# A change to a kernel

A Trainium2 kernel in raw Bass. Each change is traced through the code before it is run; then its result is given, and at the end why.

## The inputs

From the reference program:

~~~python
kernel_name = 'mk_prb_d2_jaxref_r8_62faa0'
~~~

The reference program's inputs, by name, type and shape:

~~~text
L0_attn_encoding: float32 [4, 1024, 128]
L0_attn_R: float32 [128, 128]
L0_ffn_gate_w: float32 [16, 128]
L0_ffn_w_gate: float32 [16, 128, 64]
L0_ffn_w_up: float32 [16, 128, 64]
L0_ffn_w_down: float32 [16, 64, 128]
L0_ffn_ws_gate: float32 [128, 64]
L0_ffn_ws_up: float32 [128, 64]
L0_ffn_ws_down: float32 [64, 128]
L1_attn_w_q: float32 [128, 128]
L1_attn_s_q: float32 []
L1_attn_b_q: float32 [128]
L1_attn_w_k: float32 [128, 128]
L1_attn_s_k: float32 []
L1_attn_b_k: float32 [128]
L1_attn_w_v: float32 [128, 128]
L1_attn_s_v: float32 []
L1_attn_b_v: float32 [128]
L1_attn_w_o: float32 [128, 128]
L1_attn_s_o: float32 []
L1_attn_b_o: float32 [128]
L1_ffn_g1: float32 [128]
L1_ffn_g2: float32 [128]
L1_ffn_w_down: float32 [128, 64]
L1_ffn_wq: float32 [64, 64]
L1_ffn_wk: float32 [64, 64]
L1_ffn_wv: float32 [64, 64]
L1_ffn_w_up: float32 [64, 128]
L1_ffn_router_w: float32 [128, 8]
L1_ffn_w1: float32 [8, 128, 256]
L1_ffn_w2: float32 [8, 256, 128]
L1_ffn_w3: float32 [8, 128, 256]
~~~

## The kernel

This version passes the check below. Parts that the changes do not touch are left out, as marked.

~~~python
from contextlib import ExitStack
import numpy as np
import concourse.bass as bass
from concourse import mybir
F32 = mybir.dt.float32
BF16 = mybir.dt.bfloat16
I32 = mybir.dt.int32
ALU = mybir.AluOpType
ACT = mybir.ActivationFunctionType
AX_X = mybir.AxisListType.X
P = 128
B, S, D = 4, 1024, 128
T = S // P
HALF = 512
HEADS = 16
PARTS = 3
SLOTS = PARTS + 1
HD = 8
HDC = 4
DIMS = (HD, HDC)
GH = 4
GROUPS = HEADS // GH
PER = 2 * GROUPS
CW = P // GH
MR = GH * PARTS
PAIRED, REST = PARTS * PARTS - 1, 2
ROWS, ROWS_REST = PAIRED * HD, REST * HD
ROWSC = PARTS * SLOTS * HDC
RING = 3
E0, M0 = 16, 64
E1, M1 = 8, 256
L = 64
C0 = (E0 + 1) * M0 // P + 1
C1 = E1 * M1 // P
CHUNKS = (C0, C1)
# ... lines 36 to 42 stand in the diff
SORT_GROUPS = (BLOCKS + FOUR - 1) // FOUR
SLOTS_1 = BLOCKS * P
STEP1 = 2 * P
SPREADS = 4
EPS = 1e-5
ROUTE_SCALE = 2.5
ROUTE_EPS = 1e-20
NEG = -1e30
THETA = 10000.0
SCALES = float(1.0 / np.sqrt(np.float32(HD))), float(1.0 / np.sqrt(np.float32(HDC)))
def constants():
    i = np.arange(P)
    mask_q = np.where(i[None, :] <= i[:, None], 0.0, NEG)
    swapped = lambda m: np.concatenate([m[P // 2:], m[:P // 2]])
    before = (i[:, None] < i[None, :]).astype(np.float32)
    cb = np.concatenate([np.eye(P), mask_q, swapped(mask_q), mask_q.T, swapped(mask_q.T), before, np.ones((P, P))], axis=1)
    pos = (np.arange(T)[None, :] * P + i[:, None]).astype(np.float32)
    inv = (np.float32(1.0) / np.float32(THETA) ** (np.arange(0, 4, 2, dtype=np.float32) / np.float32(4))).astype(np.float32)
    ang = (pos[:, :, None] * inv[None, None, :]).astype(np.float32)
    rev0 = np.tile(E0 - np.arange(E0), (P, 1))
    rev1 = np.tile(E1 - np.arange(E1), (P, 1))
    firsts = np.tile(P * np.arange(BLOCKS), (P, 1))
    cf = np.concatenate([np.eye(P), np.cos(ang).reshape(P, -1), np.sin(ang).reshape(P, -1), rev0, rev1, firsts], axis=1)
    return cb, np.ascontiguousarray(cf.astype(np.float32))
class Steps:
    def __init__(self, eng, sem):
        self.eng, self.sem, self.n = eng, sem, 0
    def done(self, ins):
        ins.then_inc(self.sem, 1)
        self.n += 1
    def wait(self):
        self.eng.wait_ge(self.sem, self.n)
def pieces_of(kind):
    if kind == 0:
        return [((j, j + 1), t, lo, lo + HALF) for j in range(0, GH, 2) for t in range(T) for lo in range(0, S, HALF)]
    return [((j, j + 1), t, lo, min((t + 1) * P, lo + HALF)) for j in range(0, GH, 2) for t in range(T) for lo in range(0, (t + 1) * P, HALF)]
def quads_of(kind):
    return [(half, kc, max(kc * P, half * HALF) if kind else half * HALF, (half + 1) * HALF)
            for half in range(2) for kc in range(T) if not (kind and kc * P >= (half + 1) * HALF)]
def units_of(kind, q):
    half, kc, lo, hi = QUADS[kind][q]
    return [(0, 2), (1, 3)] if kind and hi - lo <= HALF // 2 else [(j,) for j in range(GH)]
PIECES = [pieces_of(kind) for kind in (0, 1)]
QUADS = [quads_of(kind) for kind in (0, 1)]
kind_of = lambda G: G % PER // GROUPS
batch_of = lambda G: G // PER
NG = B * PER
QUAD0 = np.concatenate([[0], np.cumsum([len(QUADS[kind_of(G)]) for G in range(NG)])]).tolist()
PAIRS = (2, 3)
LAT, BACK = 0.2, 0.07
CHANGE, ISSUE = 0.093, 0.03
ACT_TAIL, DVE_TAIL = 0.12, 0.08
WIDTH, EVEN = 100, 0.15
POOL_FOR = (1,)
SILU_FOR = (1, 2, 3)
def in_rows(what, G):
    return kind_of(G) == 1 or what == "piece"
def unit_share(G):
    return 0.5 if in_rows("unit", G) else 1.0
def pass_time(cols):
    return cols * 0.422e-3
def unit_times(G, q, j):
    half, kc, lo, hi = QUADS[kind_of(G)][q]
    many = len(units_of(kind_of(G), q)[j])
    return many * (pass_time(hi - lo) + (0.08 if kind_of(G) and lo == kc * P else 0.0)), 0.067 + many * (hi - lo) * 0.8e-3
def values_parts(kind, q):
    half, kc, lo, hi = QUADS[kind][q]
    middle = (lo + hi) // 2
    return [(lo, middle), (middle, hi)] if kind and hi - lo > HALF // 2 else [(lo, hi)]
def values_time(kind, q, part):
    lo, hi = values_parts(kind, q)[part]
    return (hi - lo) * 1.7e-3
def piece_times(kind, i):
    heads, t, lo, hi = PIECES[kind][i]
    return pass_time(hi - lo) + (0.16 if kind and hi == (t + 1) * P else 0.0), 0.07 + len(heads) * (hi - lo) * 1.045e-3
class Course:
    __slots__ = ("issue", "free", "mode", "act", "dve", "pool", "unit", "piece", "quad", "part", "taken", "exped",
                 "staged", "exp_end", "values_end", "ready", "loaded", "turning", "evacuating", "outgoing", "past", "step")
    def after(self, step):
        new = Course()
# ... lines 123 to 156 left out
        for n, (G, q, j) in enumerate(self.units):
            self.first_unit.setdefault(G, n)
        for n, (G, i) in enumerate(self.stream):
# ... lines 160 to 167 left out
        G, q = self.quads[n]
# ... lines 169 to 247 left out
        for G, at in [(G, at + 6.2) for G, at in c.turning] + [(G, at) for G, at in c.ready.items() if self.first_unit[G] >= c.unit]:
# ... lines 249 to 404 left out
for window, batches in SORT_IN.items():
# ... lines 406 to 420 left out
WINDOW_OF = {b: window for window, batches in SORT_IN.items() for b in batches}
# ... lines 422 to 430 left out
        engine, item, took, after, lands = self.ops[k]
# ... lines 432 to 466 left out
        self.after = [sorted(set(op[3])) for op in ops]
# ... lines 468 to 493 left out
def schedule():
# ... lines 495 to 524 left out
        out, before = [], [None] * 7
# ... lines 526 to 604 left out
    def sorted_mixture(w, b, freed, scattered):
        ringed, turned, gated, halved, backed, copied, downs, outs, stored = [], [], [], [], [], [], [], [], []
        ins = []
        def turn(g):
# ... lines 609 to 613 left out
            if g + 2 < SORT_GROUPS:
# ... lines 615 to 621 left out
        for i in range(BLOCKS):
# ... lines 623 to 635 left out
            if n == 1 and g + 1 < SORT_GROUPS:
                turn(g + 1)
        return copied[-1], outs[-1], stored[-1], gates_of[SORT_GROUPS - 1]
# ... lines 639 to 683 left out
    for b in range(B):
# ... lines 685 to 696 left out
        else:
# ... lines 698 to 704 left out
            for n in SORT_IN.get(b, ()):
# ... lines 706 to 731 left out
def build(nc, h):
    with ExitStack() as ctx:
        total = [0]
        def sb(name, cols, dt=F32):
            total[0] += cols * (2 if dt == BF16 else 4)
            return ctx.enter_context(nc.sbuf_tensor(name, [P, cols], dt))
# ... lines 738 to 872 left out
        sx_psum sx_ready sgate_psum sgate_taken shid_ready sback_psum sback_ready sdown_done sy_ready""".split()
# ... lines 874 to 879 left out
        block_stored = [ctx.enter_context(nc.semaphore(f"block_stored{n}")) for n in range(2)]
# ... lines 881 to 885 left out
        N_CLEAR = 2 * SORT_GROUPS
# ... lines 887 to 936 left out
        def sorted_ahead(b, which):
            return len(SORTED) if which else combined_before(b - 1)
        def combined_before(window):
            return len([b for b in SORTED if WINDOW_OF[b] < window])
        SORT_RING = []
        for i in range(BLOCKS):
# ... lines 943 to 945 left out
            if i % FOUR == 1 and i // FOUR + 1 < SORT_GROUPS:
# ... lines 947 to 949 left out
        def groups_stored(n, b, g):
            return 16 * (b * len(range(n, SORT_GROUPS, 2)) + len(range(n, g, 2)))
        @block.sync
        def _(sp):
# ... lines 954 to 977 left out
            def clear():
                for n in range(2):
                    for g in range(SORT_GROUPS):
# ... lines 981 to 1003 left out
            def stack_in(G):
                b, kind, g = batch_of(G), kind_of(G), G % GROUPS
# ... lines 1006 to 1068 left out
            def sort_in(b, g):
# ... lines 1070 to 1072 left out
                before = b * SORT_GROUPS + g
                if before >= 2:
                    sp.wait_ge(s["sx_psum"], before - 1 if g >= 2 else b * SORT_GROUPS)
                sp.dma_start(in_blocks(block_x[g % 2], g), block_rows(sorted_x[b % 2], g)).then_inc(block_loaded[g % 2], 16)
            def sort_out(b, g):
                sp.wait_ge(s["sy_ready"], b * SORT_GROUPS + g + 1)
# ... lines 1079 to 1081 left out
                sp.dma_start(block_rows(sorted_y[b % 2], g), in_blocks(block_y[g % 2], g)).then_inc(block_stored[g % 2], 16)
# ... lines 1083 to 1127 left out
        def _(pool):
# ... lines 1129 to 1137 left out
            def stage_v(G):
                b, kind, g = batch_of(G), kind_of(G), G % GROUPS
# ... lines 1140 to 1223 left out
            def scatter(b, t):
                if t == 0:
                    pool.wait_ge(s["cleared"], 16 * N_CLEAR)
                    if b >= 2:
                        for n in range(2):
                            pool.wait_ge(block_loaded[n], groups_stored(n, b - 1, 0))
# ... lines 1230 to 1243 left out
            def fetch(b, k):
                (G, q), (t, choice) = FETCH_AT[b, k], divmod(k, 2)
                pool.wait_ge(s["pv_done"], QUAD0[G] + q - 1)
                if k == 0:
                    for n in range(2):
                        pool.wait_ge(block_stored[n], groups_stored(n, b + 1, 0))
# ... lines 1250 to 1290 left out
        def _(dve):
# ... lines 1292 to 1477 left out
            def before(b, stage):
# ... lines 1479 to 1523 left out
                elif stage == "qk_c":
                    dve.wait_ge(s["qkc_psum"], b + 1)
                    if combined_before(b):
                        dve.wait_ge(s["mix_ready"], 2 * combined_before(b))
# ... lines 1528 to 1566 left out
            def outputs(r, G, half):
# ... lines 1568 to 1571 left out
                elif G % PER == 0 and half == 0:
                    dve.wait_ge(s["scattered"], 16 * 2 * T * batch_of(G))
# ... lines 1574 to 1670 left out
        def _(act):
# ... lines 1672 to 1676 left out
                    act.activation(var[:], var[:], ACT.Sqrt).then_inc(s["std0_ready"], 1)
                elif stage == "encode":
                    act.wait_ge(s["encr_psum"], b + 1)
                    if b:
                        act.wait_ge(s["hid_ready"], plan.tiles_then[b][2])
                        act.wait_ge(s["down_done"], plan.tiles_then[b][2])
                        act.wait_ge(s["pv_done"], QUAD0[PER * (b - 1)])
                    act.activation(encR_of(b), (ps[0] if b else FRONT_PS)[:], ACT.Copy).then_inc(s["encr_ready"], 1)
                elif stage.startswith("scores"):
                    t = int(stage[-1])
                    keys = (t + 1) * P
                    act.wait_ge(s["max0_ready"], b * T + t + 1)
                    if t >= 2:
                        act.wait_ge(s["o0_psum"], b * T + t - 1)
                    act.activation(p0_of(b, t)[:, 0:keys], tile_ps(b, t)[:, 0:keys], ACT.Exp, bias=nmax0[:, t:t + 1],
                                   accum_out=sum0[:, t:t + 1]).then_inc(s["p0_ready"], 1)
                elif stage.startswith("turn_p"):
                    t = int(stage[-1])
                    keys = (t + 1) * P
                    act.wait_ge(s["pt_psum"], b * T + t + 1)
                    act.activation(p0_of(b, t)[:, 0:keys], tile_ps(b, t)[:, 0:keys], ACT.Copy).then_inc(s["pt_ready"], 1)
            def front_logits(r, b):
                act.wait_ge(s["ring_used"], r + 1)
                act.activation(small[0][:, 0:T * E0], small[0][:, 0:T * E0], ACT.Exp, scale=-1.0).then_inc(s["e0_ready"], 1)
            def gate(b, which, n):
                k, m = plan.step0[b, which] + n, mixture_rows(which, n % CHUNKS[which])
                act.wait_ge(s["gate_psum"], k + 1)
                if k >= 2:
                    act.wait_ge(s["gu_ready"], k - 1)
                if by_tanh(b, which):
                    act.activation(sg[k % 2][0:m, :], bank(G_BANKS[n % 2])[0:m, :], ACT.Tanh, scale=0.5).then_inc(s["sg_ready"], 1)
                else:
                    act.activation(sg[k % 2][0:m, :], bank(G_BANKS[n % 2])[0:m, :], ACT.Silu).then_inc(s["sg_ready"], 1)
            def part_of(which, part, b):
                src = (q_val, k_val, q_val)[which]
                if part:
                    act.wait_ge(s["left_done"], 6 * b + (2 * part - 1, 2 * part, 4 + part)[which])
                if which < 2 and part == 1 and b + 1 < B:
                    act.wait_ge(s["routes_stored"], 16 * (routed_before(b + 1, 0) + 1))
                if (which, part) == (0, 0) and combined_before(b):
                    act.wait_ge(s["out_stored"], 16 * 2 * combined_before(b))
                act.activation(parts[(2 * part, 2 * part + 1, part)[which]], src[:], ACT.Copy).then_inc(s["part_done"], 1)
            def before(b, stage):
                if stage in ("moments", "var_c"):
                    var = norms[1][2] if stage == "moments" else var_c
                    n = 2 * b + (1 if stage == "moments" else 2)
                    act.wait_ge(s["var_ready"], n)
                    act.activation(var[:], var[:], ACT.Sqrt).then_inc(s["std_ready"], 1)
                elif stage == "turn":
                    for half in range(2):
                        tok = slice(half * HALF, (half + 1) * HALF)
                        act.wait_ge(s["tokT_psum"], 2 * b + half + 1)
                        act.activation(xnT[:, tok], XB[:, tok], ACT.Copy).then_inc(s["xnT_ready"], 1)
                elif stage == "k":
                    act.wait_ge(s["k_psum"], b + 1)
                    act.activation(k_val[:], XB[:], ACT.Identity, bias=bias_qk[:, 1:2], scale=scale4[:, 1:2]).then_inc(s["k_used"], 1)
                elif stage == "first_parts":
                    act.wait_ge(s["q_used"], b + 1)
                    part_of(0, 0, b)
                    act.wait_ge(s["k_used"], b + 1)
                    part_of(1, 0, b)
                elif stage == "c":
                    act.wait_ge(s["ct_psum"], b + 1)
                    if combined_before(b):
                        act.wait_ge(s["mix_ready"], 2 * combined_before(b))
                    act.activation(cT[0:L, :], XB[0:L, :], ACT.Copy).then_inc(s["ct_ready"], 1)
                elif stage in ("second_parts", "third_parts"):
                    part = 1 if stage == "second_parts" else 2
                    part_of(0, part, b)
                    part_of(1, part, b)
                elif stage == "turn_c":
                    act.wait_ge(s["tc_psum"], b + 1)
                    act.wait_ge(s["part_done"], 3 * PARTS * b + 2 * PARTS)
                    act.activation(q_val[:], XA[:], ACT.Copy).then_inc(s["tc_used"], 1)
                elif stage == "parts_c0":
                    act.wait_ge(s["tc_used"], b + 1)
                    act.wait_ge(s["parts_stored"], parts_done(b, 0))
                    part_of(2, 0, b)
                elif stage in ("parts_c1", "parts_c2"):
                    part_of(2, int(stage[-1]), b)
            def unit(u, G, q, n, together):
                if (q, n) == (0, 0) and G % PER == 0 and G:
                    for k in range(2):
                        act.wait_ge(block_stored[k], groups_stored(k, batch_of(G), 0))
                v, heads = QUAD0[G] + q, units_of(kind_of(G), q)[n]
                half, kc, lo, hi = QUADS[kind_of(G)][q]
                act.wait_ge(s["st_psum"], u + 1)
                if v >= 2:
                    act.wait_ge(s["pv_done"], v - 1)
                at = half * HALF
                to, src = p_slot(v, heads[0])[:, lo - at:hi - at], bank(UNIT_BANKS[u % 3])[:, 0:len(heads) * (hi - lo)]
                if len(heads) == 2:
                    to, src = p_all[:, v % 2, heads[0]::2, lo - at:hi - at], src.rearrange("p (n k) -> p n k", n=2)
                act.activation(to, src, ACT.Exp, scale=SCALES[kind_of(G)]).then_inc(s["p_ready"], 1)
            def turn_max_beside(u, G):
                act.wait_ge(s["st_psum"], u + 1)
                act.wait_ge(max_placed, 16 * GH * G)
                act.activation(mT[0:MR, :], bank(UNIT_BANKS[u % 3])[0:MR, :].bitcast(BF16), ACT.Copy).then_inc(s["p_ready"], 1)
            def evacuate(G, half):
                n, quads = 2 * G + half, QUADS[kind_of(G)]
                act.wait_ge(s["pv_done"], QUAD0[G] + len([q for q in quads if q[0] <= half]))
                if n >= 2:
                    act.wait_ge(s["ring_psum"], OUTPUTS[n - 2] + 1)
                act.activation(o_sb[half], bank(V_BANK), ACT.Copy).then_inc(s["o_evac"], 1)
            OUTPUTS = [how[0] for what, *how in items if what == "outputs"]
            def after(b, stage):
                if stage == "turn_c":
                    for half in range(2):
                        tok = slice(half * HALF, (half + 1) * HALF)
                        act.wait_ge(s["hct_psum"], 2 * b + half + 1)
                        act.activation(heads_cT[0:L, tok], XA[0:L, tok], ACT.Copy).then_inc(s["hct_ready"], 1)
                elif stage == "moments":
                    act.wait_ge(s["varp_ready"], b + 1)
                    act.activation(norms[2][2][:], norms[2][2][:], ACT.Sqrt).then_inc(s["stdp_ready"], 1)
                elif stage == "turn_t":
                    act.wait_ge(s["po_psum"], b + 1)
                    for half in range(2):
                        tok = slice(half * HALF, (half + 1) * HALF)
                        act.wait_ge(s["tt_psum"], 2 * b + half + 1)
                        act.activation(tT[:, tok], XA[:, tok], ACT.Copy).then_inc(s["tt_ready"], 1)
                elif stage == "shift":
                    act.wait_ge(s["shift1_ready"], b + 1)
                    act.activation(small[1][:, 0:T * E1], small[1][:, 0:T * E1], ACT.Exp).then_inc(s["e1_ready"], 1)
                elif stage == "turn_r" and b in SORTED:
                    act.wait_ge(s["rt_psum"], b + 1)
                    if b:
                        act.wait_ge(s["scattered"], 16 * 2 * T * b)
                    act.activation(ranks[:], XA[:, 0:2 * E1], ACT.Copy).then_inc(s["rt_ready"], 1)
                elif stage == "turn_r":
                    act.wait_ge(s["rt_psum"], b + 1)
                    act.wait_ge(s["routes_stored"], 16 * routed_before(b, 1))
                    act.activation(routeT[1][0:E1, :], XA[0:E1, :], ACT.Copy).then_inc(s["rt_ready"], 1)
                elif stage == "turn_h":
                    act.wait_ge(s["hot_psum"], b + 1)
                    act.activation(heads_outT[:], XA[:], ACT.Copy).then_inc(s["hot_ready"], 1)
            def sort_turn(b, g):
                n, k = g % 2, b * SORT_GROUPS + g
                act.wait_ge(s["sx_psum"], k + 1)
                if g >= 2:
                    act.wait_ge(s["sgate_psum"], b * BLOCKS + FOUR * (g - 1))
                elif b:
                    act.wait_ge(s["sgate_psum"], b * BLOCKS)
                if g == 0:
                    act.wait_ge(s["hid_ready"], dense_ahead(b))
                    act.wait_ge(s["gu_ready"], dense_ahead(b))
                    act.wait_ge(s["down_done"], dense_ahead(b))
                count = min(FOUR, BLOCKS - g * FOUR) * P
                act.activation(block_xT[n][:, 0:count], sort_bank("turn", g)[:, 0:count], ACT.Copy).then_inc(s["sx_ready"], 1)
            def sort_gate(b, i):
                n, k = i % 2, b * BLOCKS + i
                act.wait_ge(s["sgate_psum"], k + 1)
                if k >= 2:
                    act.wait_ge(s["sback_psum"], k - 1)
                at = sort_bank("gate", i)
                act.activation(block_hid[n], at[:, 0:STEP1], ACT.Silu)
                act.activation(block_up[n], at[:, STEP1:], ACT.Copy).then_inc(s["sgate_taken"], 1)
            def sort_back(b, i):
                n, k = i % 2, b * BLOCKS + i
                act.wait_ge(s["sback_psum"], k + 1)
                if k >= 2:
                    act.wait_ge(s["sdown_done"], k - 1)
                act.activation(block_hidT[n], sort_bank("gate", i)[:, 0:STEP1], ACT.Copy).then_inc(s["sback_ready"], 1)
            def sort_out(b, g):
                act.wait_ge(s["sdown_done"], b * BLOCKS + min(FOUR * (g + 1), BLOCKS))
                if groups_stored(g % 2, b, g):
                    act.wait_ge(block_stored[g % 2], groups_stored(g % 2, b, g))
                count = min(FOUR, BLOCKS - g * FOUR) * D
                act.activation(block_y[g % 2][:, 0:count], bank(Y_BANK)[:, 0:count], ACT.Copy).then_inc(s["sy_ready"], 1)
# ... lines 1845 to 1870 left out
        def _(pe):
# ... lines 1872 to 1996 left out
                    pe.wait_ge(s["gu_ready"], k)
                pe.matmul(bank(U_BANK)[0:m, :], wu[:, first:first + m], xT[:, tok], start=True, stop=True).then_inc(s["up_psum"], 1)
            def before(b, stage):
                if stage == "turn":
                    pe.wait_ge(s["ring_used"], plan.ring_before[b])
                    pe.wait_ge(s["o0_used"], T * (b + 1))
                    turn(xn, XB, "tokT_psum", "tok_ready", 2 * b)
                elif stage == "q":
                    pe.wait_ge(s["xnT_ready"], 2 * b + 2)
                    wide(XB, wqkv[:, 0:D], xnT).then_inc(s["q_psum"], 1)
                elif stage == "k":
                    pe.wait_ge(s["q_used"], b + 1)
                    wide(XB, wqkv[:, D:2 * D], xnT).then_inc(s["k_psum"], 1)
                elif stage == "c":
                    pe.wait_ge(s["k_used"], b + 1)
                    wide(XB[0:L, :], w_down[:], xnT).then_inc(s["ct_psum"], 1)
                elif stage == "v":
                    pe.wait_ge(s["ct_ready"], b + 1)
                    for t in range(T):
                        ins = pe.matmul(XB[:, t * D:(t + 1) * D], xnT[:, t * P:(t + 1) * P], wqkv[:, 2 * D:], start=True, stop=True)
                    ins.then_inc(s["v_psum"], 1)
                elif stage == "v_c":
                    pe.wait_ge(s["ct_ready"], b + 1)
                    if b:
                        pe.wait_ge(s["po_used"], b)
                        pe.wait_ge(s["rt_ready"], b)
                    for t in range(T):
                        ins = pe.matmul(XA[:, t * L:(t + 1) * L], cT[0:L, t * P:(t + 1) * P], wqkv1[0:L, 2 * L:], start=True, stop=True)
                    ins.then_inc(s["vc_psum"], 1)
                elif stage == "qk_c":
                    pe.wait_ge(s["v_used"], b + 1)
                    for t in range(T):
                        ins = pe.matmul(XB[:, t * 2 * L:(t + 1) * 2 * L], cT[0:L, t * P:(t + 1) * P], wqkv1[0:L, 0:2 * L], start=True, stop=True)
                    ins.then_inc(s["qkc_psum"], 1)
                elif stage == "turn_c":
                    pe.wait_ge(s["vc_used"], b + 1)
                    pe.wait_ge(s["turned_ready"], b + 1)
                    for t in range(T):
                        ins = pe.transpose(XA[:, t * P:(t + 1) * P], turned[:, t * P:(t + 1) * P], ident_f)
                    ins.then_inc(s["tc_psum"], 1)
            def hide(dst, odd, masks, half):
                rows = slice(P // 2 * odd, P // 2 * (odd + 1))
                return pe.matmul(dst[:, P // 2 * half:P // 2 * (half + 1)], masks[half != odd][rows, :], ident_b[rows, rows],
                                 start=False, stop=True, skip_group_check=True)
            def piece(r, G, i):
                heads, t, first, end = PIECES[kind_of(G)][i]
                if i == 0:
                    pe.wait_ge(stack_loaded[G % RING], loaded(G))
                    if G % PER == 0:
                        pe.wait_ge(s["qkc_used"], batch_of(G) + 1)
                        pe.wait_ge(s["tc_used"], batch_of(G) + 1)
                slot_free(r)
                dst = [ring_pair(r)[:, n * HALF:(n + 1) * HALF] for n in range(2)]
                for n, j in enumerate(heads):
                    ins = pe.matmul(dst[n][:, 0:end - first], queries(G, j)[:, t * P:(t + 1) * P], keys(G, j)[:, first:end], start=True, stop=True)
                if kind_of(G) == 1 and end == (t + 1) * P:
                    for half in range(2):
                        for n in range(2):
                            ins = hide(dst[n][:, t * P - first:end - first], n, piece_masks, half)
                ins.then_inc(s["ring_psum"], 1)
            def turn_max(r, G):
                pe.wait_ge(s["m_split"], G + 1)
                slot_free(r)
                dst = ring_pair(r)[0:MR, 0:HALF].bitcast(BF16)
                for t in range(T):
                    ins = pe.transpose(dst[:, t * P:(t + 1) * P], m_parts[:, t * MR:(t + 1) * MR], ident_b)
                ins.then_inc(s["ring_psum"], 1)
            def turn_max_beside(u, G):
                pe.wait_ge(s["m_split"], G + 1)
                pe.wait_ge(s["p_ready"], u - 2)
                dst = bank(UNIT_BANKS[u % 3])[0:MR, :].bitcast(BF16)
                for t in range(T):
                    ins = pe.transpose(dst[:, t * P:(t + 1) * P], m_parts[:, t * MR:(t + 1) * MR], ident_b)
                ins.then_inc(s["st_psum"], 1)
            def unit(u, G, q, j, together):
                half, kc, lo, hi = QUADS[kind_of(G)][q]
                if (q, j) == (0, 0):
                    pe.wait_ge(max_placed, 16 * GH * (G + 1))
                    if G % PER == 0:
                        pe.wait_ge(s["sg_ready"], plan.steps_then[batch_of(G)])
                        pe.wait_ge(s["gu_ready"], plan.steps_then[batch_of(G)])
                        pe.wait_ge(s["y_used"], HALVES[batch_of(G)])
                        if G:
                            pe.wait_ge(s["sy_ready"], batch_of(G) * SORT_GROUPS)
                if together == 2:
                    return
                count = 2 if together else 1
                if u + count > 3:
                    pe.wait_ge(s["p_ready"], u + count - 3)
                dst = [bank(UNIT_BANKS[(u + n) % 3]) for n in range(count)]
                heads = units_of(kind_of(G), q)[j:j + count]
                blocks = [(n, k, heads[n][k], slice(k * (hi - lo), (k + 1) * (hi - lo))) for k in range(len(heads[0])) for n in range(count)]
                ins = [None] * count
                for n, k, head, to in blocks:
                    ins[n] = pe.matmul(dst[n][:, to], with_rest(k_stack, G, head)[:, kc * P:(kc + 1) * P], with_rest(q_stack, G, head)[:, lo:hi], start=k == 0, stop=True,
                                       skip_group_check=k > 0)
                if kind_of(G) == 1 and lo == kc * P:
                    for part in range(2):
                        for n, k, head, to in blocks:
                            ins[n] = hide(dst[n][:, to], head % 2, unit_masks, part)
                for n in range(count):
                    ins[n].then_inc(s["st_psum"], 1)
            HALVES = {}
            halves = 0
            for what, *how in plan.of("DVE"):
                if what == "mixed":
                    halves += 1
                elif what == "unit" and how[2:4] == [0, 0]:
                    HALVES[batch_of(how[1])] = HALVES.get(batch_of(how[1]), halves)
            def values(G, q, part):
                v, kind = QUAD0[G] + q, kind_of(G)
                half, kc, lo, hi = QUADS[kind][q]
                n, at = 2 * G + half, half * HALF
                first, end = values_parts(kind, q)[part]
                if kc == 0 and part == 0:
                    pe.wait_ge(s["v_staged"], G + 1 + 4)
                    if n:
                        pe.wait_ge(s["o_evac"], n)
                    if G % PER == 0:
                        pe.wait_ge(s["hid_ready"], plan.steps_then[batch_of(G)])
                pe.wait_ge(s["p_ready"], plan.quad_end[G, q])
                for j in range(GH):
                    ins = pe.matmul(bank(V_BANK)[CW * j:CW * (j + 1), first - at:end - at], v_st[G % 2][:, kc, j, :], p_slot(v, j)[:, first - at:end - at],
                                    start=kc == 0 and part == 0, stop=(half, kc) in LAST_KEYS[kind], skip_group_check=True)
                if end == hi:
                    ins.then_inc(s["pv_done"], 1)
            LAST_KEYS = ((0, T - 1), (1, T - 1)), ((0, T // 2 - 1), (1, T - 1))
            def outputs(r, G, half):
                pe.wait_ge(s["o_evac"], 2 * G + half + 1)
                slot_free(r)
                for t in range(T // 2):
                    ins = pe.transpose(ring_pair(r)[:, t * P:(t + 1) * P], o_sb[half][:, t * P:(t + 1) * P], ident_f)
                ins.then_inc(s["ring_psum"], 1)
            def after(b, stage):
                if stage == "turn_c":
                    pe.wait_ge(s["ring_used"], OUTPUTS_OF[b])
                    pe.wait_ge(s["o_evac"], 2 * PER * (b + 1))
                    for t in range(T):
                        ins = pe.matmul(XA[0:L, t * P:(t + 1) * P], heads_c[:, t * L:(t + 1) * L], ident_f, start=True, stop=True)
                        if t % (T // 2) == T // 2 - 1:
                            ins.then_inc(s["hct_psum"], 1)
                elif stage == "up":
                    pe.wait_ge(s["hct_ready"], 2 * b + 2)
                    for t in range(T):
                        ins = pe.matmul(XA[:, t * D:(t + 1) * D], heads_cT[0:L, t * P:(t + 1) * P], w_up[0:L, :], start=True, stop=True)
                        if t % (T // 2) == T // 2 - 1:
                            ins.then_inc(s["up_res"], 1)
                elif stage == "turn_t":
                    pe.wait_ge(s["po_used"], b + 1)
                    turn(t_norm, XA, "tt_psum", "tn_ready", 2 * b)
                elif stage == "logits":
                    pe.wait_ge(s["tt_ready"], 2 * b + 2)
                    for t in range(T):
                        ins = pe.matmul(XA[:, t * E1:(t + 1) * E1], tT[:, t * P:(t + 1) * P], router[:], start=True, stop=True)
                    ins.then_inc(s["logit1_psum"], 1)
                elif stage == "turn_r" and b in SORTED:
                    pe.wait_ge(s["counted"], b + 1)
                    pe.wait_ge(s["shift1_ready"], b + 1)
                    pe.matmul(XA[:, 0:E1], lanes_before, totals[:], start=True, stop=True)
                    pe.matmul(XA[:, E1:2 * E1], lanes_all, totals[:], start=True, stop=True).then_inc(s["rt_psum"], 1)
                elif stage == "turn_r":
                    pe.wait_ge(s["route_ready1"], 1)
                    pe.wait_ge(s["shift1_ready"], b + 1)
                    turn_routes(XA, 1).then_inc(s["rt_psum"], 1)
                elif stage == "turn_h":
                    pe.wait_ge(s["res_ready"], 2 * b + 2)
                    for t in range(T):
# ... lines 2164 to 2170 left out
            def bank_ready(b, *use):
                r = SORT_RING.index(use)
                if r >= 3:
                    kind, n = SORT_RING[r - 3]
                    if kind == "turn":
                        pe.wait_ge(s["sx_ready"], b * SORT_GROUPS + n + 1)
                    else:
                        pe.wait_ge(s["sback_ready"], b * BLOCKS + n + 1)
            def sort_turn(b, g):
# ... lines 2180 to 2186 left out
                pe.wait_ge(block_loaded[g % 2], groups_stored(g % 2, b, g) + 16)
# ... lines 2188 to 2192 left out
            def sort_gate(b, i):
# ... lines 2194 to 2199 left out
                pe.wait_ge(s["sx_ready"], b * SORT_GROUPS + g + 1)
# ... lines 2201 to 2208 left out
            def sort_down(b, i):
                g, n = divmod(i, FOUR)
                pe.wait_ge(s["sback_ready"], b * BLOCKS + i + 1)
                if n == 0 and b * SORT_GROUPS + g:
                    pe.wait_ge(s["sy_ready"], b * SORT_GROUPS + g)
# ... lines 2214 to 2220 left out
            for what, *how in items:
                if what == "outputs":
                    OUTPUTS_OF[batch_of(how[1])] = how[0] + 1
# ... lines 2224 to 2300 left out
~~~

## The check

Each version is built for the chip and then run in the instruction-level simulator with its race detector on. The run must end, and the outputs must be finite and agree with the reference within bounds. A version can fail by a data race, a semaphore race, a deadlock, NaN or inf, wrong values, a read of memory that it has not written, or a refusal by the build. The simulator fills memory that was never written with NaN and refuses most reads of bytes that still belong to an earlier tile.

## Change 1, to the kernel above

~~~diff
--- before.py
+++ after.py
@@ -36,7 +36,7 @@
 EXPERTS = (E0, E1)
 LOADS_OF = 16
 SORTED = (0, 1, 2)
-SORT_IN = {1: (0,), 2: (1,), 3: (2,)}
+SORT_IN = {2: (0,), 3: (1, 2)}
 PACED = (0, 1)
 BLOCKS = 2 * T + E1 - 1
 FOUR = 4
~~~

### Trace

1. The diff has one hunk. `SORT_IN` goes from `{1: (0,), 2: (1,), 3: (2,)}` to `{2: (0,), 3: (1, 2)}`. It feeds `WINDOW_OF`, the loop at 405, `combined_before`, `sorted_ahead` and the `for n in SORT_IN.get(b, ())` loop in `schedule`. Through these it touches the `mix_ready` and `out_stored` thresholds and the fetch windows over `sorted_y[b % 2]`. No shape, allocation or bank changes.

2. Numbers. `BLOCKS` = 2·8+8−1 = 23 and `SORT_GROUPS` = 6 if `FOUR` is 4. `groups_stored(n, b, 0)` = 16·3·b = 48b for each of the two semaphores. `WINDOW_OF` becomes {0: 2, 1: 3, 2: 3}. `combined_before(b)` for b = 0..3 goes from 0, 0, 1, 2 to 0, 0, 0, 1.

3. Does the expert computation itself move? At the first unit of batch b the tensor queue runs `pe.wait_ge(s["sy_ready"], batch_of(G) * SORT_GROUPS)`, and ACT waits for `block_stored` at 48·b. At b=1 these need 6 groups evacuated and 48 on each store semaphore, all from batch 0. If batch 0's blocks were issued only in window 2, `sort_down` would stand behind this wait and the queues would never advance.

4. That suspicion rests on `SORT_IN` placing `sorted_mixture`. The thresholds in step 3 count by batch, while `combined_before` counts by window. The call of `sorted_mixture(w, b, freed, scattered)` is among the omitted lines. The `SORT_IN` loop stands inside an `else:` after seven omitted lines. The split in counting fits computation fixed at b+1 with only the fetch and mix placed by `SORT_IN`. The printed lines do not prove the deadlock, and it stays a real possibility.

5. Lowered thresholds: ACT stage "c" at b=2 formerly waited `mix_ready` ≥ 2 and now has no wait. No mix has been placed before window 2, so no earlier combine uses that storage. At b=3 the wait is 2·1 = 2, exactly batch 0's two mixes. DVE's `qk_c` has the same form. `part_of(0, 0, 3)` waits `out_stored` ≥ 32 instead of 64, matching one combined batch. The thresholds follow the moved work.

6. Does `sorted_y` survive the delay? Batch 0 writes half 0, batch 1 half 1, batch 2 half 0 again. Batch 0's fetch is in window 2, and batch 2's results exist only after batch 2's `after` stages, beyond that window's attention. Batch 1 keeps half 1, and no batch 3 is sorted to overwrite it. In window 3 batches 1 and 2 read different halves. Two halves are just enough. The explicit wait against overwriting would be in omitted lines 1079–1081.

7. Does the fetch see complete rows? `fetch` waits for both `block_stored` semaphores at `groups_stored(n, b + 1, 0)`: 48 for batch 0, 96 for batch 1, 144 for batch 2. If computation stays at b+1 all are reached before window 3's units, because ACT waits for 144 there. The full count is what the Trainium skill's DMA page asks for before data may be read.

8. `sorted_x` reuse: `scatter(2, 0)` waits for `block_loaded` at `groups_stored(n, 1, 0)` = 48, batch 0's loads. This does not depend on the combine window. `ranks` is guarded by `scattered` at 16·2·8·b = 256b, so it also keeps its protection.

9. Could slot indices, combine weights or the partial output of batch 0 be overwritten in `after(1)`, now that its combine comes later? The same holds for batch 1 against `after(2)`. Those buffers and their writers are in omitted lines. No printed line shows a single copy and none shows a copy per batch, so this remains open.

10. Window 3 carries two batches: 2·16 fetches if each has k = 0..15. The `SORT_IN` values are tuples, and both the loop at 405 and `WINDOW_OF` iterate `batches`, so two in one window is a form the code accepts. The mixes count two per batch, and 2·3 = 6 remains the final total. `sorted_ahead(b, 1)` stays 3, and `sorted_ahead(3, 0)` = `combined_before(2)` goes from 1 to 0, consistent with the later combine.

11. Weighing: the strongest fault candidate is the step 3 cycle at the first unit of batch 1, followed by the persistence question in step 9. Neither follows from printed lines. The window-based thresholds track the moved combine, and the two `sorted_y` halves fit the new lifetimes. The forecast is a narrow pass. The riskiest access is batch 0's delayed fetch from half 0, closed for readiness by the `block_stored` wait in `fetch`.

Verdict before the run: it passes the check (chance of passing: 54 in 100).

### Result

The version deadlocked.

~~~text
DeadlockException: Deadlock detected!
simulate(): machine quiescent with 6 timeline(s) still parked — deadlock:
  Core 0: ACT waits for SP, SP waits for ACT.
  Core 0: ACT is stuck at I-8633 (EventSemaphore, just before kernel.py:1770): block_stored0 (Sem217) is 0 and must be >= 48. SP I-776 (DMACopy, kernel.py:1082) would add 16, but comes 198 instructions after I-528, where SP is stuck; 8 more instructions would add to it.
  Core 0: SP is stuck at I-528 (DMACopy, kernel.py:1065): p_ready (Sem162) is 423 and must be >= 486. ACT I-8635 (Activation, kernel.py:1770) would add 1, but comes 3 instructions after I-8633, where ACT is stuck; 1268 more instructions would add to it.
  Core 0: PE is stuck at I-17691 (EventSemaphore, just before kernel.py:2091): sy_ready (Sem203) is 0 and must be >= 6. ACT I-10151 (Activation, kernel.py:1844) would add 1, but comes 1012 instructions after I-8633, where ACT is stuck; 17 more instructions would add to it.
  Core 0: DVE is stuck at I-4487 (TensorReduce, kernel.py:1557): ring_psum (Sem157) is 283 and must be >= 284. PE I-17698 (Matmult, kernel.py:2051) would add 1, but comes 5 instructions after I-17691, where PE is stuck; 692 more instructions would add to it.
  Core 0: PL is stuck at I-1601 (EventSemaphore, just before kernel.py:1154): ring_used (Sem158) is 283 and must be >= 316. DVE I-4487 (TensorReduce, kernel.py:1557) would add 1, but DVE is stuck at it; 692 more instructions would add to it.
~~~

## Trying a fix

Step 3 named this fault: `block_stored0` at 0 against 48 is ACT's wait, and `sy_ready` at 0 against 6 is PE's. The repair must count only batches placed up to the current window, as `combined_before(batch_of(G) + 1)` does, in both waits.

~~~diff
--- before.py
+++ after.py
@@ -1756,7 +1756,7 @@
                     part_of(2, int(stage[-1]), b)
             def unit(u, G, q, n, together):
-                if (q, n) == (0, 0) and G % PER == 0 and G:
+                if (q, n) == (0, 0) and G % PER == 0 and combined_before(batch_of(G) + 1):
                     for k in range(2):
-                        act.wait_ge(block_stored[k], groups_stored(k, batch_of(G), 0))
+                        act.wait_ge(block_stored[k], groups_stored(k, combined_before(batch_of(G) + 1), 0))
                 v, heads = QUAD0[G] + q, units_of(kind_of(G), q)[n]
                 half, kc, lo, hi = QUADS[kind_of(G)][q]
@@ -2077,6 +2077,6 @@
                         pe.wait_ge(s["gu_ready"], plan.steps_then[batch_of(G)])
                         pe.wait_ge(s["y_used"], HALVES[batch_of(G)])
-                        if G:
-                            pe.wait_ge(s["sy_ready"], batch_of(G) * SORT_GROUPS)
+                        if combined_before(batch_of(G) + 1):
+                            pe.wait_ge(s["sy_ready"], combined_before(batch_of(G) + 1) * SORT_GROUPS)
                 if together == 2:
                     return
~~~

Window 1 now has no such wait, window 2 asks for 48 and 6, and window 3 for 144 and 18, which match the work placed by then. With the old `SORT_IN` the counts are unchanged. The main risk is a fault that the deadlock hid: `dense_ahead(b)` and the routing data of batches 0 and 1 may still assume one window of delay, and batches 1 and 2 now run back to back. That leaves it near even. Chance of passing: 50 in 100.

The patched version passed the check.

The run confirms that both waits, recounted by window, end the deadlock, and that no second fault shows in the simulator; the patched version was not run on a chip. The patch cures the fault and keeps the whole new `SORT_IN`. It adds no order. Neither hunk was tested alone. The forecast's worry over `dense_ahead(b)`, the routing data and batches 1 and 2 back to back was a guess at left-out lines, and no such fault showed.

## Why change 1 failed

A wait that a queue passes before a window's units may ask only for work that does not itself stand behind that wait, on its own queue or through the waits of other queues. Before the change, `combined_before(batch_of(G) + 1)` was 1, 2, 3 for batches 1, 2, 3, equal to the batch number, so both waits were safe. The new table gives 0, 1, 3. The Trainium skill's hang page names an unsatisfiable set of semaphore waits as a cause of hangs, so a chip would hang too (not run).

The trace in hindsight. Step 3 found both waits and the right condition. Step 4 then turned away, saying the split in counting "fits computation fixed at b+1", and steps 7 and 11 leaned on that.
It was not tested that under the old table the batch number and the window count are equal at these waits, so the split proved nothing. The printed code pointed to a move: `schedule` has `for n in SORT_IN.get(b, ())`, and `sorted_mixture(w, b, freed, scattered)` takes a batch. Its body turns groups, walks `for i in range(BLOCKS)`, and keeps `gated`, `downs`, `outs` and `stored`, so it likely places computation and stores, not only the combine. The messages bear this out: the store at line 1082 on SP and the `sy_ready` increment at line 1844 on ACT both come after the point where their queue is stuck.
Step 8's claim that batch 0's loads do not depend on the window falls with it, though the patched version leaves that wait alone. Step 9's open question about overwritten indices or weights showed no fault in the run; the patch does not touch those lines.

To carry over. When a table that places work in windows changes, recompute for every batch each wait that counts that work by batch number, and check that its producers are now issued before it on every queue in the chain.
